# First raw Bass version of the whole pre-norm adjacency GNN kernel: five engine programs, hand-placed semaphores, two layers pipelined over sixteen groups of four batches

A Trainium2 kernel in raw Bass, reviewed for correctness before it was run.

## The reference

~~~python
import numpy as np
import jax
import jax.numpy as jnp
def _softmax(x, axis=-1):
    return jax.nn.softmax(x, axis=axis)
def _gelu(x):
    return jax.nn.gelu(x, approximate=True)
def _silu(x):
    return jax.nn.silu(x)
def _sigmoid(x):
    return jax.nn.sigmoid(x)
def _layernorm(x, axis=-1, eps=1e-05):
    m = jnp.mean(x, axis=axis, keepdims=True)
    v = jnp.var(x, axis=axis, keepdims=True)
    return (x - m) / jnp.sqrt(v + eps)
def _scatter_add(tgt, idx, src, axis=0):
    return tgt.at[idx].add(src)
def _segment_sum(src, seg, n):
    return jax.ops.segment_sum(src, seg, n)
kernel_name = 'mk_adj_preln_d1_adj_r2_ed9cec'
def setup_inputs(seed: int=0):
    np.random.seed(seed)
    _w = jnp.asarray
    def _rec_inputs():
        import jax
        import jax.numpy as jnp
        _gk = jax.random.key(seed)
        x = -0.0004039 + 1 * jax.random.normal(jax.random.fold_in(_gk, 1), (64, 128, 384), jnp.float32)
        _a = jax.random.bernoulli(jax.random.fold_in(_gk, 2), 0.015625, (64, 128, 128))
        _a = jnp.logical_or(_a, jnp.swapaxes(_a, -1, -2))
        _a = jnp.logical_or(_a, jnp.eye(128, dtype=bool))
        _af = _a.astype(jnp.float32)
        adj = _af
        return (x, adj)
    x, adj = _rec_inputs()
    def _L0_gnn_setup():
        import jax, jax.numpy as jnp
        import numpy as np
        B, S, H, L = (32, 256, 384, 2)
        def _layer_norm(z, a, b, eps=0.001):
            mu = jnp.mean(z, axis=-1, keepdims=True)
            sigma = jnp.std(z, axis=-1, keepdims=True, ddof=1)
            return (z - mu) / (sigma + eps) * a + b
        key = jax.random.key(seed)
        ks = jax.random.split(key, 6)
        hidden_state = jax.random.normal(ks[0], (B, S, H), dtype=jnp.float32)
        adjacency_matrix = (jax.random.uniform(ks[1], (B, S, S)) < 0.2).astype(jnp.float32)
        W_left = 0.05 * jax.random.normal(ks[2], (L, H, H), dtype=jnp.float32)
        W_right = 0.05 * jax.random.normal(ks[3], (L, H, H), dtype=jnp.float32)
        W_lin = 0.05 * jax.random.normal(ks[4], (L, H, H), dtype=jnp.float32)
        b_lin = jnp.zeros((L, H), dtype=jnp.float32)
        ln_a = jnp.ones((L, H), dtype=jnp.float32)
        ln_b = jnp.zeros((L, H), dtype=jnp.float32)
        return {'hidden_state': hidden_state, 'adjacency_matrix': adjacency_matrix, 'W_left': W_left, 'W_right': W_right, 'W_lin': W_lin, 'b_lin': b_lin, 'ln_a': ln_a, 'ln_b': ln_b}
    _L0_gnn_all = _L0_gnn_setup()
    _L0_gnn_in = {k: v for k, v in _L0_gnn_all.items() if k in ('W_left', 'W_right', 'W_lin', 'b_lin', 'ln_a', 'ln_b')}
    del _L0_gnn_all
    return {'x': x, 'adj': adj, 'L0_gnn_W_left': _L0_gnn_in['W_left'], 'L0_gnn_W_right': _L0_gnn_in['W_right'], 'L0_gnn_W_lin': _L0_gnn_in['W_lin'], 'L0_gnn_b_lin': _L0_gnn_in['b_lin'], 'L0_gnn_ln_a': _L0_gnn_in['ln_a'], 'L0_gnn_ln_b': _L0_gnn_in['ln_b']}
def reference(x, adj, L0_gnn_W_left, L0_gnn_W_right, L0_gnn_W_lin, L0_gnn_b_lin, L0_gnn_ln_a, L0_gnn_ln_b):
    import jax
    import jax.numpy as jnp
    def _L0_gnn_ref(hidden_state, adjacency_matrix, W_left, W_right, W_lin, b_lin, ln_a, ln_b):
        import jax, jax.numpy as jnp
        import numpy as np
        B, S, H, L = (32, 256, 384, 2)
        def _layer_norm(z, a, b, eps=0.001):
            mu = jnp.mean(z, axis=-1, keepdims=True)
            sigma = jnp.std(z, axis=-1, keepdims=True, ddof=1)
            return (z - mu) / (sigma + eps) * a + b
        temper = float(np.sqrt(H))
        adj = adjacency_matrix
        adj_tri = jnp.triu(adj, k=1)
        diag_mask = jnp.triu(adj, k=0) - adj_tri
        h = hidden_state
        for l in range(L):
            m_left = jnp.einsum('bsh,oh->bso', h, W_left[l])
            m_right = jnp.einsum('bsh,oh->bso', h, W_right[l])
            u_left = jnp.einsum('bih,bjh->bij', h, m_left) / temper
            u_right = jnp.einsum('bih,bjh->bij', h, m_right) / temper
            u = u_left * adj_tri + u_left * diag_mask + u_right * jnp.swapaxes(adj_tri, 1, 2)
            delta_exp_u = jnp.exp(u) * adj
            attention = delta_exp_u / (jnp.sum(delta_exp_u, axis=2, keepdims=True) + 1e-10)
            h_lin = jnp.einsum('bsh,oh->bso', h, W_lin[l]) + b_lin[l]
            ctx = jnp.matmul(attention, h_lin)
            h = jax.nn.relu(_layer_norm(ctx, ln_a[l], ln_b[l]))
        return h
    h = jnp.maximum(_layernorm(x, axis=-1), 0.0)
    x = x + _L0_gnn_ref(h, adj, L0_gnn_W_left, L0_gnn_W_right, L0_gnn_W_lin, L0_gnn_b_lin, L0_gnn_ln_a, L0_gnn_ln_b)
    return x
_drawn_inputs = setup_inputs
def setup_inputs(seed=0):
    import zlib
    import numpy as np
    out = dict(_drawn_inputs(seed))
    spreads = {'L0_gnn_b_lin': (0.0, 0.1), 'L0_gnn_ln_a': (1.0, 0.2), 'L0_gnn_ln_b': (0.0, 0.1)}
    factors = {}
    for name, (base, spread) in spreads.items():
        noise = np.random.default_rng([zlib.crc32(name.encode()), seed]).standard_normal(out[name].shape)
        drawn = base * np.exp(spread * noise) if base else spread * noise
        out[name] = jnp.asarray(drawn.astype(out[name].dtype))
    for name, factor in factors.items():
        out[name] = (out[name] * factor).astype(out[name].dtype)
    return out
~~~

## The kernel

A first version; none has passed the check yet.

The kernel layer-normalises x, runs two adjacency-masked attention layers and adds the residual, four batches at a time. Layer 1 of one group is interleaved with layer 0 of the next, so every engine always has work. Matmuls run in float32r on operands split into a high and a low part, with three products per contraction to keep near-fp32 accuracy. Softmax sums come from a ones column in `h_lin`, and the softmax division is folded into the layer norm's denominator.

~~~python
import concourse.bass as bass
from concourse import mybir
from contextlib import ExitStack
def adj_gnn_kernel(nc, x, adj, W_left, W_right, W_lin, b_lin, ln_a, ln_b, out):
    f32 = mybir.dt.float32
    f32r = mybir.dt.float32r
    ALU = mybir.AluOpType
    ACT = mybir.ActivationFunctionType
    BATCHES, S, H = x.shape
    LAYERS = W_left.shape[0]
    GROUP = 4
    GROUPS = BATCHES // GROUP
    PAIRS = GROUP // 2
    CH = H // 128
    COLS = GROUP * S
    HW = H + 2
    BLOCKS = 2 * CH
    HALF = BLOCKS // 2
    LAST = GROUPS - 1
    INV_TEMPER = 1.0 / float(H) ** 0.5
    DDOF = (H / (H - 1.0)) ** 0.5
    EPS_LN, EPS_IN, EPS_SUM = 1e-3, 1e-5, 1e-10
    PARTS = ((0, 0), (0, 1), (1, 0))
    def turn(layer, g):
        if layer == 0:
            return 0 if isinstance(g, int) and g == 0 else 2 * g - 1
        return 2 * GROUPS - 1 if isinstance(g, int) and g == LAST else 2 * g + 2
    x_g = x.rearrange("(g b) s h -> g s b h", b=GROUP)
    out_g = out.rearrange("(g b) s h -> g s b h", b=GROUP)
    adj_g = adj.rearrange("(g b) i j -> g i b j", b=GROUP)
    ctx = ExitStack()
    with ctx:
        def sb(name, shape, dt=f32):
            return ctx.enter_context(nc.sbuf_tensor(name, shape, dt))
        def sem(name):
            return ctx.enter_context(nc.semaphore(name))
        w_raw = sb("w_raw", [128, 2, CH, H])
        w_pair = [sb(f"w_pair{p}", [128, LAYERS, 2, CH, H], f32r) for p in range(2)]
        w_linT = [sb(f"w_linT{p}", [128, LAYERS, CH, H], f32r) for p in range(2)]
        bias_row = sb("bias_row", [128, LAYERS, H])
        a_row = sb("a_row", [128, H])
        b_row = sb("b_row", [128, H])
        a_col = sb("a_col", [128, CH])
        b_col = sb("b_col", [128, CH])
        ident = sb("ident", [128, 128])
        tri = sb("tri", [128, 2, 128])
        half_pow = sb("half_pow", [128, GROUP])
        neg_half_pow = sb("neg_half_pow", [128, GROUP])
        x_in = sb("x_in", [128, GROUP, H])
        x_res = sb("x_res", [128, GROUP, H])
        adj_in = sb("adj_in", [128, GROUP, 128])
        adjT = sb("adjT", [128, 2, GROUP, 128])
        mask = sb("mask", [128, 2, GROUP, 2, 128])
        hT = [[sb(f"hT{l}{p}", [128, CH, COLS], f32r) for p in range(2)] for l in range(LAYERS)]
        nT = [sb(f"nT{p}", [128, CH, GROUP, 2, 128], f32r) for p in range(2)]
        h_lin = [sb(f"h_lin{p}", [128, GROUP, HW], f32r) for p in range(2)]
        expT = [sb(f"expT{p}", [128, GROUP, 128], f32r) for p in range(2)]
        lin_full = sb("lin_full", [128, GROUP, H])
        hT_full = sb("hT_full", [128, 2, COLS])
        u_masked = sb("u_masked", [128, PAIRS, 2, 2, 128])
        u_sum = sb("u_sum", [128, PAIRS, 2, 128])
        e_full = sb("e_full", [128, PAIRS, 2, 128])
        em_full = sb("em_full", [128, PAIRS, 2, 128])
        xn = sb("xn", [128, GROUP, H])
        z = [sb(f"z{l}", [128, GROUP, H]) for l in range(LAYERS)]
        x_bn = sb("x_bn", [128, GROUP, 6])
        x_mv = sb("x_mv", [128, GROUP, 2])
        x_var = sb("x_var", [128, GROUP])
        x_rstd = sb("x_rstd", [128, GROUP])
        c_bn = sb("c_bn", [128, GROUP, 6])
        c_mv = sb("c_mv", [128, GROUP, 2])
        c_eps = sb("c_eps", [128, GROUP])
        c_std = sb("c_std", [128, GROUP])
        c_den = sb("c_den", [128, GROUP])
        c_inv = sb("c_inv", [128, GROUP])
        c_shift = sb("c_shift", [128, GROUP])
        bank = [ctx.enter_context(nc.psum_tensor(f"bank{i}", [128, COLS], f32)) for i in range(8)]
        project_bank = bank[0:3]
        linear_bank = bank[3:5]
        score_bank = bank[5:7]
        context_bank = bank[3:7]
        turn_bank = bank[7]
        raw_loaded = sem("raw_loaded")
        vec_loaded = sem("vec_loaded")
        pair_hi = sem("pair_hi")
        pair_lo = sem("pair_lo")
        linT_mm = sem("linT_mm")
        linT_hi = sem("linT_hi")
        linT_lo = sem("linT_lo")
        const_base = sem("const_base")
        const_ready = sem("const_ready")
        x_loaded = sem("x_loaded")
        xres_loaded = sem("xres_loaded")
        adj_loaded = sem("adj_loaded")
        out_stored = sem("out_stored")
        x_stats = sem("x_stats")
        x_moments = sem("x_moments")
        x_vareps = sem("x_vareps")
        x_scale = sem("x_scale")
        x_normed = sem("x_normed")
        adj_turned = sem("adj_turned")
        adj_copied = sem("adj_copied")
        mask_made = sem("mask_made")
        project_mm = sem("project_mm")
        project_hi = sem("project_hi")
        project_lo = sem("project_lo")
        linear_mm = sem("linear_mm")
        linear_full = sem("linear_full")
        linear_hi = sem("linear_hi")
        linear_lo = sem("linear_lo")
        score_mm = sem("score_mm")
        score_masked = sem("score_masked")
        score_sum = sem("score_sum")
        score_exp = sem("score_exp")
        exp_masked = sem("exp_masked")
        exp_hi = sem("exp_hi")
        exp_lo = sem("exp_lo")
        context_mm = sem("context_mm")
        ctx_stats = sem("ctx_stats")
        ctx_moments = sem("ctx_moments")
        ctx_std = sem("ctx_std")
        ctx_den = sem("ctx_den")
        ctx_inv = sem("ctx_inv")
        ctx_shift = sem("ctx_shift")
        ctx_normed = sem("ctx_normed")
        turn_mm = sem("turn_mm")
        turn_full = sem("turn_full")
        turn_hi = sem("turn_hi")
        turn_lo = sem("turn_lo")
        out_scaled = sem("out_scaled")
        out_shifted = sem("out_shifted")
        out_relu = sem("out_relu")
        out_done = sem("out_done")
        block = ctx.enter_context(nc.Block())
        MATS = 3 * LAYERS
        LINS = LAYERS
        def raw_source(n):
            if n < LINS:
                return W_lin[n]
            l, m = divmod(n - LINS, 2)
            return (W_left, W_right)[m][l]
        @block.sync
        def _(sp):
            def load_raw(n):
                sp.dma_start(w_raw[:, n % 2], raw_source(n).rearrange("(c p) h -> p c h", p=128)
                             ).then_inc(raw_loaded, 16)
            def load_x(g):
                sp.dma_start(x_in[:, :, :], x_g[g]).then_inc(x_loaded, 16)
            def load_adj(g):
                sp.dma_start(adj_in[:, :, :], adj_g[g]).then_inc(adj_loaded, 16)
            load_x(0)
            load_raw(0)
            load_raw(1)
            load_adj(0)
            with nc.allow_non_contiguous_dma("a few hundred words, once"):
                sp.dma_start(a_col[:, :], ln_a[0].rearrange("(c p) -> p c", p=128)).then_inc(vec_loaded, 16)
                sp.dma_start(b_col[:, :], ln_b[0].rearrange("(c p) -> p c", p=128)).then_inc(vec_loaded, 16)
            for l in range(LAYERS):
                sp.dma_start(bias_row[:, l], b_lin[l:l + 1, :].to_broadcast([128, H])).then_inc(vec_loaded, 16)
            sp.dma_start(a_row[:, :], ln_a[1:2, :].to_broadcast([128, H])).then_inc(vec_loaded, 16)
            sp.dma_start(b_row[:, :], ln_b[1:2, :].to_broadcast([128, H])).then_inc(vec_loaded, 16)
            for n in range(2, MATS):
                if n < LINS + 2:
                    sp.wait_ge(linT_mm, CH * (n - 1))
                else:
                    sp.wait_ge(pair_lo, n - 1 - LINS)
                load_raw(n)
            sp.wait_ge(x_normed, GROUP)
            load_x(1)
            def iteration(g, has_prev, has_next):
                if has_next:
                    sp.wait_ge(mask_made, 2 * (g + 1))
                    load_adj(g + 1)
                if has_prev:
                    sp.wait_ge(out_stored, 16 * (g - 1))
                    sp.dma_start(x_res[:, :, :], x_g[g - 1]).then_inc(xres_loaded, 16)
                if has_next and not (isinstance(g, int) and g + 2 > LAST):
                    sp.wait_ge(x_normed, GROUP * (g + 2))
                    load_x(g + 2)
                if has_prev:
                    sp.wait_ge(out_done, g)
                    sp.dma_start(out_g[g - 1], z[1][:, :, :]).then_inc(out_stored, 16)
            iteration(0, False, True)
            with sp.Fori(1, LAST - 3, 2) as g:
                iteration(g, True, True)
                iteration(g + 1, True, True)
            iteration(LAST - 2, True, True)
            iteration(LAST - 1, True, True)
            iteration(LAST, True, False)
            sp.wait_ge(out_stored, 16 * LAST)
            sp.dma_start(x_res[:, :, :], x_g[LAST]).then_inc(xres_loaded, 16)
            sp.wait_ge(out_done, GROUPS)
            sp.dma_start(out_g[LAST], z[1][:, :, :]).then_inc(out_stored, 16)
            sp.wait_ge(out_stored, 16 * GROUPS)
        @block.tensor
        def _(pe):
            def setup():
                pe.wait_ge(const_ready, 3)
                for n in range(LINS):
                    pe.wait_ge(raw_loaded, 16 * (n + 1))
                    for c in range(CH):
                        for o in range(CH):
                            mm = pe.transpose(bank[1 + CH * n + c][:, o * 128:(o + 1) * 128],
                                              w_raw[:, n % 2, o, c * 128:(c + 1) * 128], ident[:, :])
                        mm.then_inc(linT_mm, 1)
            def project(layer, g, k):
                t = turn(layer, g)
                m, c = divmod(k, CH)
                if k == 0:
                    pe.wait_ge(turn_lo, CH * (t + 1))
                if isinstance(t, int) and t == 0:
                    if k >= 3:
                        pe.wait_ge(project_lo, k - 2)
                    pe.wait_ge(pair_lo, 2 if m else 1)
                else:
                    pe.wait_ge(project_lo, BLOCKS * t + k - 2)
                n = 0
                for o in range(CH):
                    for ws, hs in PARTS:
                        mm = pe.matmul(project_bank[k % 3][:, :], w_pair[ws][:, layer, m, o, c * 128:(c + 1) * 128],
                                       hT[layer][hs][:, o, :], start=(n == 0), stop=(n == 3 * CH - 1))
                        n += 1
                mm.then_inc(project_mm, 1)
            def linear(layer, g):
                t = turn(layer, g)
                first = isinstance(t, int) and t == 0
                if first:
                    pe.wait_ge(linT_lo, LINS * CH)
                for b in range(GROUP):
                    if b >= 2:
                        pe.wait_ge(linear_full, GROUP * t + b - 1)
                    elif not first:
                        pe.wait_ge(ctx_normed, GROUP * (t - 1) + b + 1)
                    n = 0
                    for c in range(CH):
                        for hs, ws in PARTS:
                            mm = pe.matmul(linear_bank[b % 2][:, 0:H], hT[layer][hs][:, c, b * S:(b + 1) * S],
                                           w_linT[ws][:, layer, c, :], start=(n == 0), stop=(n == 3 * CH - 1))
                            n += 1
                    mm.then_inc(linear_mm, 1)
            def scores(layer, g):
                t = turn(layer, g)
                pe.wait_ge(project_lo, BLOCKS * (t + 1))
                for p in range(PAIRS):
                    if not (isinstance(t, int) and t == 0):
                        pe.wait_ge(ctx_normed, GROUP * (t - 1) + 3 + p)
                    for b in (2 * p, 2 * p + 1):
                        n = 0
                        for c in range(CH):
                            for hs, ns in PARTS:
                                mm = pe.matmul(score_bank[p][:, (b % 2) * 2 * S:(b % 2 + 1) * 2 * S],
                                               hT[layer][hs][:, c, b * S:(b + 1) * S],
                                               nT[ns][:, c, b, :, :].rearrange("p m i -> p (m i)"),
                                               start=(n == 0), stop=(n == 3 * CH - 1))
                                n += 1
                    mm.then_inc(score_mm, 1)
            def context(layer, g):
                t = turn(layer, g)
                for b in range(GROUP):
                    if b < 2:
                        pe.wait_ge(linear_full, GROUP * t + 3 + b)
                    else:
                        pe.wait_ge(score_masked, PAIRS * t + b - 1)
                    if b % 2 == 0:
                        pe.wait_ge(exp_lo, PAIRS * t + b // 2 + 1)
                    pe.wait_ge(linear_lo, GROUP * t + b + 1)
                    for n, (es, ls) in enumerate(PARTS):
                        w = HW if ls == 0 else H
                        mm = pe.matmul(context_bank[b][:, 0:w], expT[es][:, b, :], h_lin[ls][:, b, 0:w],
                                       start=(n == 0), stop=(n == 2))
                    mm.then_inc(context_mm, 1)
            def turnover(t, c, src):
                if c == 0 and not (isinstance(t, int) and t == 0):
                    pe.wait_ge(turn_full, CH * t)
                elif c > 0:
                    pe.wait_ge(turn_full, CH * t + c)
                for b in range(GROUP):
                    mm = pe.transpose(turn_bank[:, b * S:(b + 1) * S], src[:, b, c * 128:(c + 1) * 128], ident[:, :])
                mm.then_inc(turn_mm, 1)
            def turnover_x(g, c):
                if c == 0:
                    pe.wait_ge(x_normed, GROUP * (g + 1))
                    if not (isinstance(g, int) and g == 0):
                        pe.wait_ge(adj_copied, g)
                turnover(turn(0, g), c, xn)
            def turnover_z(g, c):
                if c == 0:
                    pe.wait_ge(ctx_normed, GROUP * (turn(0, g) + 1))
                turnover(turn(1, g), c, z[0])
            def adjacency(g, last_turnover):
                pe.wait_ge(turn_full, CH * (last_turnover + 1))
                pe.wait_ge(adj_loaded, 16 * (g + 1))
                for b in range(GROUP):
                    mm = pe.transpose(turn_bank[:, b * S:(b + 1) * S], adj_in[:, b, :], ident[:, :])
                mm.then_inc(adj_turned, 1)
            def iteration(g, has_prev, has_next):
                linear(0, g)
                scores(0, g)
                if has_prev:
                    for k in range(HALF):
                        project(1, g - 1, k)
                context(0, g)
                for k in range(HALF):
                    if has_prev:
                        project(1, g - 1, HALF + k)
                    if has_next:
                        turnover_x(g + 1, k)
                if has_prev:
                    linear(1, g - 1)
                    scores(1, g - 1)
                nxt = (0, g + 1) if has_next else (1, g)
                for k in range(HALF):
                    if has_next:
                        project(*nxt, k)
                    turnover_z(g, k)
                if not has_next:
                    for k in range(HALF):
                        project(*nxt, k)
                if has_prev:
                    context(1, g - 1)
                project(*nxt, HALF)
                if has_next:
                    adjacency(g + 1, turn(1, g))
                for k in range(HALF + 1, BLOCKS):
                    project(*nxt, k)
            setup()
            for c in range(CH):
                turnover_x(0, c)
            adjacency(0, 0)
            for k in range(BLOCKS):
                project(0, 0, k)
            iteration(0, False, True)
            with pe.Fori(1, LAST, 2) as g:
                iteration(g, True, True)
                iteration(g + 1, True, True)
            iteration(LAST, True, False)
            linear(1, LAST)
            scores(1, LAST)
            context(1, LAST)
        @block.scalar
        def _(act):
            def setup():
                for n in range(LINS):
                    for c in range(CH):
                        act.wait_ge(linT_mm, CH * n + c + 1)
                        act.activation(w_linT[0][:, n, c, :], bank[1 + CH * n + c][:, 0:H], ACT.Copy).then_inc(linT_hi, 1)
                for n in range(LINS, MATS):
                    l, m = divmod(n - LINS, 2)
                    act.wait_ge(raw_loaded, 16 * (n + 1))
                    act.activation(w_pair[0][:, l, m], w_raw[:, n % 2], ACT.Copy).then_inc(pair_hi, 1)
            def project(layer, g, k):
                t = turn(layer, g)
                m, c = divmod(k, CH)
                act.wait_ge(project_mm, BLOCKS * t + k + 1)
                act.activation(nT[0][:, c, :, m, :], project_bank[k % 3].rearrange("p (b i) -> p b i", b=GROUP),
                               ACT.Copy).then_inc(project_hi, 1)
            def linear(layer, g):
                t = turn(layer, g)
                for b in range(GROUP):
                    act.wait_ge(linear_full, GROUP * t + b + 1)
                    act.activation(h_lin[0][:, b, 0:H], lin_full[:, b, :], ACT.Copy).then_inc(linear_hi, 1)
            def exponent(layer, g, p):
                t = turn(layer, g)
                act.wait_ge(score_sum, PAIRS * t + p + 1)
                act.activation(e_full[:, p], u_sum[:, p], ACT.Exp).then_inc(score_exp, 1)
            def exponent_hi(layer, g, p):
                t = turn(layer, g)
                act.wait_ge(exp_masked, PAIRS * t + p + 1)
                act.activation(expT[0][:, 2 * p:2 * p + 2, :], em_full[:, p], ACT.Copy).then_inc(exp_hi, 1)
            def normalise(layer, g, b):
                t = turn(layer, g)
                if b == 0:
                    act.wait_ge(ctx_shift, t + 1)
                    if layer == 1 and not (isinstance(g, int) and g == 0):
                        act.wait_ge(out_stored, 16 * g)
                act.activation(z[layer][:, b, :], context_bank[b][:, 0:H], ACT.Identity,
                               bias=c_shift[:, b:b + 1], scale=c_inv[:, b:b + 1]).then_inc(ctx_normed, 1)
            def turnover(t, c, affine):
                act.wait_ge(turn_mm, CH * t + c + 1)
                slot = c % 2
                if c == 2 or not (isinstance(t, int) and t == 0):
                    act.wait_ge(turn_lo, CH * t + (0, -1, 1)[c])
                if affine:
                    act.activation(hT_full[:, slot], turn_bank[:, :], ACT.Relu, bias=b_col[:, c:c + 1],
                                   scale=a_col[:, c:c + 1]).then_inc(turn_full, 1)
                else:
                    act.activation(hT_full[:, slot], turn_bank[:, :], ACT.Relu).then_inc(turn_full, 1)
            def adjacency(g, slot):
                act.wait_ge(adj_turned, g + 1)
                act.activation(adjT[:, slot].rearrange("p b i -> p (b i)"), turn_bank[:, :], ACT.Copy).then_inc(adj_copied, 1)
            def iteration(g, slot, has_prev, has_next):
                linear(0, g)
                exponent(0, g, 0)
                exponent(0, g, 1)
                if has_prev:
                    project(1, g - 1, 0)
                exponent_hi(0, g, 0)
                exponent_hi(0, g, 1)
                if has_prev:
                    for k in range(1, HALF + 1):
                        project(1, g - 1, k)
                normalise(0, g, 0)
                normalise(0, g, 1)
                if has_next:
                    turnover(turn(0, g + 1), 0, False)
                normalise(0, g, 2)
                normalise(0, g, 3)
                for k in range(1, HALF):
                    if has_prev:
                        project(1, g - 1, HALF + k)
                    if has_next:
                        turnover(turn(0, g + 1), k, False)
                if has_prev:
                    linear(1, g - 1)
                    exponent(1, g - 1, 0)
                    exponent(1, g - 1, 1)
                nxt = (0, g + 1) if has_next else (1, g)
                if not has_next:
                    for k in range(HALF):
                        turnover(turn(1, g), k, True)
                project(*nxt, 0)
                if has_next:
                    turnover(turn(1, g), 0, True)
                if has_prev:
                    exponent_hi(1, g - 1, 0)
                    exponent_hi(1, g - 1, 1)
                for k in range(1, HALF):
                    project(*nxt, k)
                    if has_next:
                        turnover(turn(1, g), k, True)
                project(*nxt, HALF)
                if has_prev:
                    normalise(1, g - 1, 0)
                    normalise(1, g - 1, 1)
                if has_next:
                    adjacency(g + 1, 1 - slot)
                if has_prev:
                    normalise(1, g - 1, 2)
                    normalise(1, g - 1, 3)
                for k in range(HALF + 1, BLOCKS):
                    project(*nxt, k)
            act.wait_ge(vec_loaded, 16 * 6)
            setup()
            for c in range(CH):
                turnover(0, c, False)
            adjacency(0, 0)
            for k in range(BLOCKS):
                project(0, 0, k)
            iteration(0, 0, False, True)
            with act.Fori(1, LAST, 2) as g:
                iteration(g, 1, True, True)
                iteration(g + 1, 0, True, True)
            iteration(LAST, LAST % 2, True, False)
            linear(1, LAST)
            for p in range(PAIRS):
                exponent(1, LAST, p)
            for p in range(PAIRS):
                exponent_hi(1, LAST, p)
            for b in range(GROUP):
                normalise(1, LAST, b)
        @block.vector
        def _(dve):
            def setup():
                for n in range(LINS):
                    for c in range(CH):
                        dve.wait_ge(linT_hi, CH * n + c + 1)
                        dve.tensor_tensor(w_linT[1][:, n, c, :], bank[1 + CH * n + c][:, 0:H],
                                          w_linT[0][:, n, c, :].bitcast(f32), ALU.subtract).then_inc(linT_lo, 1)
                for n in range(LINS, MATS):
                    l, m = divmod(n - LINS, 2)
                    dve.wait_ge(pair_hi, n - LINS + 1)
                    dve.tensor_tensor(w_pair[1][:, l, m], w_raw[:, n % 2], w_pair[0][:, l, m].bitcast(f32),
                                      ALU.subtract).then_inc(pair_lo, 1)
            def project(layer, g, k):
                t = turn(layer, g)
                m, c = divmod(k, CH)
                dve.wait_ge(project_hi, BLOCKS * t + k + 1)
                dve.tensor_tensor(nT[1][:, c, :, m, :], project_bank[k % 3].rearrange("p (b i) -> p b i", b=GROUP),
                                  nT[0][:, c, :, m, :].bitcast(f32), ALU.subtract).then_inc(project_lo, 1)
            def linear(layer, g):
                t = turn(layer, g)
                def full(b):
                    dve.wait_ge(linear_mm, GROUP * t + b + 1)
                    dve.tensor_tensor(lin_full[:, b, :], linear_bank[b % 2][:, 0:H], bias_row[:, layer, :],
                                      ALU.add).then_inc(linear_full, 1)
                def low(b):
                    dve.wait_ge(linear_hi, GROUP * t + b + 1)
                    dve.tensor_tensor(h_lin[1][:, b, 0:H], lin_full[:, b, :], h_lin[0][:, b, 0:H].bitcast(f32),
                                      ALU.subtract).then_inc(linear_lo, 1)
                full(0)
                for b in range(1, GROUP):
                    full(b)
                    low(b - 1)
                low(GROUP - 1)
            def scores(layer, g, slot):
                t = turn(layer, g)
                for p in range(PAIRS):
                    dve.wait_ge(score_mm, PAIRS * t + p + 1)
                    if p == 0:
                        dve.wait_ge(mask_made, 2 * (g + 1))
                    dve.tensor_tensor(u_masked[:, p].rearrange("p b m i -> p (b m i)"), score_bank[p][:, :],
                                      mask[:, slot, 2 * p:2 * p + 2].rearrange("p b m i -> p (b m i)"),
                                      ALU.mult).then_inc(score_masked, 1)
                    dve.wait_ge(score_masked, PAIRS * t + p + 1)
                    dve.tensor_tensor(u_sum[:, p], u_masked[:, p, :, 0, :], u_masked[:, p, :, 1, :],
                                      ALU.add).then_inc(score_sum, 1)
            def context_stats(layer, g):
                t = turn(layer, g)
                for b in range(GROUP):
                    dve.wait_ge(context_mm, GROUP * t + b + 1)
                    dve.bn_stats(c_bn[:, b, :], context_bank[b][:, 0:H]).then_inc(ctx_stats, 1)
                    dve.tensor_scalar(c_eps[:, b:b + 1], context_bank[b][:, H:H + 1], EPS_SUM, EPS_LN,
                                      ALU.add, ALU.mult).then_inc(ctx_moments, 1)
                for b in range(GROUP):
                    dve.wait_ge(ctx_stats, GROUP * t + b + 1)
                    dve.bn_aggr(c_mv[:, b, :], c_bn[:, b, :]).then_inc(ctx_moments, 1)
            def context_scale(layer, g):
                t = turn(layer, g)
                dve.wait_ge(ctx_std, t + 1)
                dve.scalar_tensor_tensor(out=c_den[:, :], in0=c_std[:, :], scalar=DDOF, in1=c_eps[:, :],
                                         op0=ALU.mult, op1=ALU.add).then_inc(ctx_den, 1)
                dve.wait_ge(ctx_den, t + 1)
                dve.reciprocal(c_inv[:, :], c_den[:, :]).then_inc(ctx_inv, 1)
                dve.wait_ge(ctx_inv, t + 1)
                dve.scalar_tensor_tensor(out=c_shift[:, :], in0=c_mv[:, :, 0], scalar=-1.0, in1=c_inv[:, :],
                                         op0=ALU.mult, op1=ALU.mult).then_inc(ctx_shift, 1)
            def x_statistics(g):
                dve.wait_ge(x_loaded, 16 * (g + 1))
                for b in range(GROUP):
                    dve.bn_stats(x_bn[:, b, :], x_in[:, b, :]).then_inc(x_stats, 1)
                for b in range(GROUP):
                    dve.wait_ge(x_stats, GROUP * g + b + 1)
                    dve.bn_aggr(x_mv[:, b, :], x_bn[:, b, :]).then_inc(x_moments, 1)
                dve.wait_ge(x_moments, GROUP * (g + 1))
                dve.tensor_scalar(x_var[:, :], x_mv[:, :, 1], EPS_IN, None, ALU.add).then_inc(x_vareps, 1)
            def x_normalise(g):
                dve.wait_ge(x_scale, g + 1)
                for b in range(GROUP):
                    dve.tensor_scalar(xn[:, b, :], x_in[:, b, :], x_mv[:, b, 0:1], x_rstd[:, b:b + 1],
                                      ALU.subtract, ALU.mult).then_inc(x_normed, 1)
            def turnover(layer, t, c):
                slot = c % 2
                dve.wait_ge(turn_full, CH * t + c + 1)
                dve.tensor_copy(hT[layer][0][:, c, :], hT_full[:, slot]).then_inc(turn_hi, 1)
                dve.wait_ge(turn_hi, CH * t + c + 1)
                dve.tensor_tensor(hT[layer][1][:, c, :], hT_full[:, slot], hT[layer][0][:, c, :].bitcast(f32),
                                  ALU.subtract).then_inc(turn_lo, 1)
            def iteration(g, slot, has_prev, has_next):
                linear(0, g)
                scores(0, g, slot)
                if has_next:
                    x_statistics(g + 1)
                if has_prev:
                    project(1, g - 1, 0)
                    project(1, g - 1, 1)
                if has_next:
                    x_normalise(g + 1)
                if has_prev:
                    project(1, g - 1, 2)
                context_stats(0, g)
                if has_prev:
                    project(1, g - 1, HALF)
                context_scale(0, g)
                if has_next:
                    turnover(0, turn(0, g + 1), 0)
                for k in range(1, HALF):
                    if has_prev:
                        project(1, g - 1, HALF + k)
                    if has_next:
                        turnover(0, turn(0, g + 1), k)
                if has_prev:
                    linear(1, g - 1)
                    scores(1, g - 1, 1 - slot)
                nxt = (0, g + 1) if has_next else (1, g)
                if not has_next:
                    for k in range(HALF):
                        turnover(1, turn(1, g), k)
                for k in range(HALF):
                    project(*nxt, k)
                    if has_next:
                        turnover(1, turn(1, g), k)
                if has_prev:
                    context_stats(1, g - 1)
                project(*nxt, HALF)
                if has_prev:
                    context_scale(1, g - 1)
                for k in range(HALF + 1, BLOCKS):
                    project(*nxt, k)
            x_statistics(0)
            x_normalise(0)
            dve.wait_ge(vec_loaded, 16 * 6)
            setup()
            for c in range(CH):
                turnover(0, 0, c)
            for k in range(BLOCKS):
                project(0, 0, k)
            iteration(0, 0, False, True)
            with dve.Fori(1, LAST, 2) as g:
                iteration(g, 1, True, True)
                iteration(g + 1, 0, True, True)
            iteration(LAST, LAST % 2, True, False)
            linear(1, LAST)
            scores(1, LAST, LAST % 2)
            context_stats(1, LAST)
            context_scale(1, LAST)
        @block.gpsimd
        def _(pool):
            def setup():
                pool.memset(ident[:, :], 0.0).then_inc(const_base, 1)
                pool.memset(tri[:, :, :], INV_TEMPER).then_inc(const_base, 1)
                pool.memset(h_lin[0][:, :, H:HW].bitcast(f32), 0.0).then_inc(const_base, 1)
                pool.memset(half_pow[:, :], 0.5).then_inc(const_base, 1)
                pool.memset(neg_half_pow[:, :], -0.5).then_inc(const_base, 1)
                pool.wait_ge(const_base, 5)
                pool.affine_select(out=ident[:, :], in_=ident[:, :], compare_op=ALU.not_equal, fill=1.0,
                                   base=0, pattern=[[-1, 128]], channel_multiplier=1).then_inc(const_ready, 1)
                pool.memset(h_lin[0][:, :, H:H + 1].bitcast(f32), 1.0).then_inc(const_ready, 1)
                pool.affine_select(out=tri[:, 0, :], in_=tri[:, 0, :], compare_op=ALU.is_ge, fill=0.0,
                                   base=0, pattern=[[-1, 128]], channel_multiplier=1).then_inc(const_ready, 1)
                pool.affine_select(out=tri[:, 1, :], in_=tri[:, 1, :], compare_op=ALU.is_ge, fill=0.0,
                                   base=-1, pattern=[[1, 128]], channel_multiplier=-1).then_inc(const_ready, 1)
            def x_power(g):
                pool.wait_ge(x_vareps, g + 1)
                pool.tensor_tensor(x_rstd[:, :], x_var[:, :], neg_half_pow[:, :], ALU.pow).then_inc(x_scale, 1)
            def exponent(layer, g, slot):
                t = turn(layer, g)
                for p in range(PAIRS):
                    pool.wait_ge(score_exp, PAIRS * t + p + 1)
                    pool.tensor_tensor(em_full[:, p], e_full[:, p], adjT[:, slot, 2 * p:2 * p + 2, :],
                                       ALU.mult).then_inc(exp_masked, 1)
                for p in range(PAIRS):
                    pool.wait_ge(exp_hi, PAIRS * t + p + 1)
                    pool.tensor_tensor(expT[1][:, 2 * p:2 * p + 2, :], em_full[:, p],
                                       expT[0][:, 2 * p:2 * p + 2, :].bitcast(f32), ALU.subtract).then_inc(exp_lo, 1)
            def context_std(layer, g):
                t = turn(layer, g)
                pool.wait_ge(ctx_moments, 2 * GROUP * (t + 1))
                pool.tensor_tensor(c_std[:, :], c_mv[:, :, 1], half_pow[:, :], ALU.pow).then_inc(ctx_std, 1)
            def masks(g, slot):
                pool.wait_ge(adj_copied, g + 1)
                tri_of = [tri[:, m:m + 1, :].to_broadcast([128, GROUP, 128]) for m in range(2)]
                pool.tensor_tensor(mask[:, slot, :, 0, :], adjT[:, slot], tri_of[0], ALU.mult).then_inc(mask_made, 1)
                pool.tensor_tensor(mask[:, slot, :, 1, :], adj_in[:, :, :], tri_of[1], ALU.mult).then_inc(mask_made, 1)
            def finish(g):
                t = turn(1, g)
                pool.wait_ge(ctx_normed, GROUP * (t + 1))
                rows = [r[:, :].unsqueeze(1).to_broadcast([128, GROUP, H]) for r in (a_row, b_row)]
                pool.tensor_tensor(z[1][:, :, :], z[1][:, :, :], rows[0], ALU.mult).then_inc(out_scaled, 1)
                pool.wait_ge(out_scaled, g + 1)
                pool.tensor_tensor(z[1][:, :, :], z[1][:, :, :], rows[1], ALU.add).then_inc(out_shifted, 1)
                pool.wait_ge(out_shifted, g + 1)
                pool.tensor_scalar(z[1][:, :, :], z[1][:, :, :], 0.0, None, ALU.max).then_inc(out_relu, 1)
                pool.wait_ge(out_relu, g + 1)
                pool.wait_ge(xres_loaded, 16 * (g + 1))
                pool.tensor_tensor(z[1][:, :, :], z[1][:, :, :], x_res[:, :, :], ALU.add).then_inc(out_done, 1)
            def iteration(g, slot, has_prev, has_next):
                if has_next:
                    x_power(g + 1)
                exponent(0, g, slot)
                context_std(0, g)
                if has_prev:
                    exponent(1, g - 1, 1 - slot)
                    context_std(1, g - 1)
                if has_next:
                    masks(g + 1, 1 - slot)
                if has_prev:
                    finish(g - 1)
            setup()
            x_power(0)
            pool.wait_ge(const_ready, 4)
            masks(0, 0)
            iteration(0, 0, False, True)
            with pool.Fori(1, LAST, 2) as g:
                iteration(g, 1, True, True)
                iteration(g + 1, 0, True, True)
            iteration(LAST, LAST % 2, True, False)
            exponent(1, LAST, LAST % 2)
            context_std(1, LAST)
            finish(LAST)
_INS = ["x", "adj", "L0_gnn_W_left", "L0_gnn_W_right", "L0_gnn_W_lin", "L0_gnn_b_lin", "L0_gnn_ln_a", "L0_gnn_ln_b"]
_OUT = ((64, 128, 384), "float32")
def kernel(**inputs):
    import numpy as _np
    import concourse.bacc as _bacc
    from concourse import mybir as _mybir
    from concourse.bass_utils import run_bass_kernel_spmd as _run
    nc = _bacc.Bacc("TRN2", target_bir_lowering=False, num_devices=1)
    arrays, args = {}, []
    for name in _INS:
        a = _np.ascontiguousarray(inputs[name])
        arrays[f"in_{name}_dram"] = a
        args.append(nc.dram_tensor(f"in_{name}_dram", a.shape, _mybir.dt.from_np(a.dtype), kind="ExternalInput").ap())
    args.append(nc.dram_tensor("out_0_dram", _OUT[0], _mybir.dt.from_np(_np.dtype(_OUT[1])), kind="ExternalOutput").ap())
    adj_gnn_kernel(nc, *args)
    r = _run(nc, [arrays], core_ids=[0])
    return r.results[0]["out_0_dram"]
~~~

## The check

The check is the build for the chip, then a run in the instruction-level simulator with its race detector on. The run must end, and the outputs must be finite and agree with the reference within bounds. The ways it can end:

A. it passes
B. a data race: two accesses to the same memory (SBUF, PSUM or DRAM) that nothing orders, a PSUM bank conflict among them
C. a semaphore race: a wait that different increments can meet, or an increment or clear that is not ordered with a wait and can change what the wait sees
D. deadlock or hang: instructions wait on each other for ever, whether the build finds the cycle, the simulator stops, or the run times out
E. NaN or inf turns up in an output or on the way
F. wrong values: finite, but they differ from the reference by more than the check allows
G. a read of memory that was never written or still holds another tile's data, or an access out of bounds
H. the build refuses the kernel: no space, an operand or instruction that the hardware rules do not allow, or a check of the builder such as low-precision accumulation
I. the chip stops the program with an error

## The review, before the run

**Turn numbering.** `turn` orders the stages (0,0)=0, (0,1)=1, (1,0)=2, …, (0,15)=29, (1,14)=30, (1,15)=31. PE, ACT, DVE and Pool all walk the turns in that order. The compute loops cover g = 1..14. The SP loop covers 1..12, followed by three explicit calls. The counts agree.

**PSUM.**
- Project block B reuses the bank of B-3 and waits `project_lo >= B-2`, which is exact. DVE reads only after `project_hi`.
- Banks 3 to 6 serve linear, scores and context. `linear_full`, `score_masked` and `ctx_normed` guard each handover, with correct indices for b = 0..3.
- The setup transposes use banks 1 to 6. They are drained before `linT_lo >= 6` or the first `turn_lo`.
- Bank 7 alternates between turnovers and adjacency. In the last iteration `turnover_z` does not wait for `adj_copied`, but its `ctx_normed` wait follows ACT's adjacency copy in program order.

**SBUF reuse.**
- The `hT_full` thresholds 3t, 3t-1 and 3t+1 match the slot users.
- `nT` is rewritten only after `project_mm` of the next turn, which PE issues after the previous scores.
- `h_lin`, `expT`, `em_full`, `u_sum` and `c_inv` are each covered through the previous context or `ctx_normed`.
- `adjT` and `mask` slots are rewritten only after layer 1 of group g-1 has consumed them.
- Same-engine read-after-write pairs all carry a wait (`score_masked`, `turn_hi`, `ctx_den`, `out_scaled`).

**Deadlock.** Tracing iterations 0, a middle g and 15 gives no cycle. `x_power` needs only `x_statistics`, and the Pool result that DVE waits for before it, `mask_made` in `scores`, comes from `masks`, which Pool issues before that `x_power`. SP's `load_x(g + 2)` waits on a normalisation already reachable.

**Math.** Transposed scores, the two triangles, the ddof factor, `(sum + 1e-10) * 1e-3` and the affine terms match the reference. Column H is written by both 386-wide products. No unwritten column is read.

**Space.** SBUF comes to about 204,000 bytes per partition, under the roughly 208 KiB usable. PSUM is exactly eight banks. There are 51 semaphores.

**DMA semaphores.** `x_loaded`, `adj_loaded`, `xres_loaded` and `out_stored` each have at most one transfer in flight. The next transfer is issued only after the previous wait has been consumed. `vec_loaded` has six in flight, but every waiter asks for the full 96.

`raw_loaded` is different, and it is the place that deserves the least trust. SP issues `load_raw(0)` and `load_raw(1)` back to back. Both use `.then_inc(raw_loaded, 16)`, and nothing waits between them. PE then does `pe.wait_ge(raw_loaded, 16 * (n + 1))`, which is 16 for n = 0.

A DMA's sixteen increments come from engines that finish independently. Eight from load 0 and eight from load 1 also make 16. The Trainium skill's page "DMA: Bandwidth & Descriptors" describes this case: two transfers in flight on one semaphore let a partial wait pass early, and completion is not FIFO per issuing engine.

The pattern repeats. `load_raw(2)` needs only `linT_mm >= 3`, so it can be in flight while PE still waits for 32 on load 1. `load_raw(3)` can overlap load 2 while ACT waits for 48. The buffers themselves are protected against overwrite by `linT_mm` and `pair_lo`. What is ambiguous is which transfer met the wait. A detector that does not treat one queue's completions as ordered will report it. One semaphore per `w_raw` slot would remove the doubt, since a slot's next load is issued only after its previous contents are used.

**Remaining build doubts.** These are Pool `ALU.pow` in `tensor_tensor`, float32r outputs on Pool, and the f32 `memset` into `h_lin[0]` that a float32r matmul later reads. All look deliberate, and the even width 386 suits float32r. No shown rule forbids them.

Chances: A 35%, B 5%, C 42%, D 2%, E 1%, F 3%, G 2%, H 9%, I 1%.

Forecast: C

## The result

The version failed with a semaphore race.

~~~text
SemaphoreRace: PE (I-170) waits for semaphore $100 raw_loaded >= 16, which can be met by SP (I-53) (incremented it to 16) and also by SP (I-54) (incremented it to 32): on hardware the wait may pass after either.
~~~

## The repair

A later version passed the same check. Against the failing version:

~~~diff
--- before.py
+++ after.py
@@ -46,6 +46,7 @@
         tri = sb("tri", [128, 2, 128])
         half_pow = sb("half_pow", [128, GROUP])
         neg_half_pow = sb("neg_half_pow", [128, GROUP])
+        CONSTS = 4
         x_in = sb("x_in", [128, GROUP, H])
         x_res = sb("x_res", [128, GROUP, H])
         adj_in = sb("adj_in", [128, GROUP, 128])
@@ -80,7 +81,7 @@
         score_bank = bank[5:7]
         context_bank = bank[3:7]
         turn_bank = bank[7]
-        raw_loaded = sem("raw_loaded")
+        raw_loaded = [sem(f"raw_loaded{i}") for i in range(2)]
         vec_loaded = sem("vec_loaded")
         pair_hi = sem("pair_hi")
         pair_lo = sem("pair_lo")
@@ -129,7 +130,6 @@
         turn_lo = sem("turn_lo")
         out_scaled = sem("out_scaled")
         out_shifted = sem("out_shifted")
-        out_relu = sem("out_relu")
         out_done = sem("out_done")
         block = ctx.enter_context(nc.Block())
         MATS = 3 * LAYERS
@@ -143,7 +143,7 @@
         def _(sp):
             def load_raw(n):
                 sp.dma_start(w_raw[:, n % 2], raw_source(n).rearrange("(c p) h -> p c h", p=128)
-                             ).then_inc(raw_loaded, 16)
+                             ).then_inc(raw_loaded[n % 2], 16)
             def load_x(g):
                 sp.dma_start(x_in[:, :, :], x_g[g]).then_inc(x_loaded, 16)
             def load_adj(g):
@@ -195,9 +195,9 @@
         @block.tensor
         def _(pe):
             def setup():
-                pe.wait_ge(const_ready, 3)
+                pe.wait_ge(const_ready, CONSTS)
                 for n in range(LINS):
-                    pe.wait_ge(raw_loaded, 16 * (n + 1))
+                    pe.wait_ge(raw_loaded[n % 2], 16 * (n // 2 + 1))
                     for c in range(CH):
                         for o in range(CH):
                             mm = pe.transpose(bank[1 + CH * n + c][:, o * 128:(o + 1) * 128],
@@ -346,7 +346,7 @@
                         act.activation(w_linT[0][:, n, c, :], bank[1 + CH * n + c][:, 0:H], ACT.Copy).then_inc(linT_hi, 1)
                 for n in range(LINS, MATS):
                     l, m = divmod(n - LINS, 2)
-                    act.wait_ge(raw_loaded, 16 * (n + 1))
+                    act.wait_ge(raw_loaded[n % 2], 16 * (n // 2 + 1))
                     act.activation(w_pair[0][:, l, m], w_raw[:, n % 2], ACT.Copy).then_inc(pair_hi, 1)
             def project(layer, g, k):
                 t = turn(layer, g)
@@ -492,9 +492,12 @@
                     full(b)
                     low(b - 1)
                 low(GROUP - 1)
-            def scores(layer, g, slot):
+            def scores(layer, g, slot, x_next=None):
                 t = turn(layer, g)
                 for p in range(PAIRS):
+                    if p == 1 and x_next is not None:
+                        x_statistics(x_next)
+                        dve.wait_ge(x_stats, GROUP * (x_next + 1))
                     dve.wait_ge(score_mm, PAIRS * t + p + 1)
                     if p == 0:
                         dve.wait_ge(mask_made, 2 * (g + 1))
@@ -509,10 +512,11 @@
                 for b in range(GROUP):
                     dve.wait_ge(context_mm, GROUP * t + b + 1)
                     dve.bn_stats(c_bn[:, b, :], context_bank[b][:, 0:H]).then_inc(ctx_stats, 1)
+                dve.wait_ge(ctx_stats, GROUP * (t + 1))
+                for b in range(GROUP):
                     dve.tensor_scalar(c_eps[:, b:b + 1], context_bank[b][:, H:H + 1], EPS_SUM, EPS_LN,
                                       ALU.add, ALU.mult).then_inc(ctx_moments, 1)
                 for b in range(GROUP):
-                    dve.wait_ge(ctx_stats, GROUP * t + b + 1)
                     dve.bn_aggr(c_mv[:, b, :], c_bn[:, b, :]).then_inc(ctx_moments, 1)
             def context_scale(layer, g):
                 t = turn(layer, g)
@@ -528,8 +532,8 @@
                 dve.wait_ge(x_loaded, 16 * (g + 1))
                 for b in range(GROUP):
                     dve.bn_stats(x_bn[:, b, :], x_in[:, b, :]).then_inc(x_stats, 1)
-                for b in range(GROUP):
-                    dve.wait_ge(x_stats, GROUP * g + b + 1)
+            def x_moments_of(g):
+                for b in range(GROUP):
                     dve.bn_aggr(x_mv[:, b, :], x_bn[:, b, :]).then_inc(x_moments, 1)
                 dve.wait_ge(x_moments, GROUP * (g + 1))
                 dve.tensor_scalar(x_var[:, :], x_mv[:, :, 1], EPS_IN, None, ALU.add).then_inc(x_vareps, 1)
@@ -545,11 +549,18 @@
                 dve.wait_ge(turn_hi, CH * t + c + 1)
                 dve.tensor_tensor(hT[layer][1][:, c, :], hT_full[:, slot], hT[layer][0][:, c, :].bitcast(f32),
                                   ALU.subtract).then_inc(turn_lo, 1)
-            def iteration(g, slot, has_prev, has_next):
+            def finish(g):
+                dve.wait_ge(xres_loaded, 16 * (g + 1))
+                dve.wait_ge(out_shifted, g + 1)
+                dve.scalar_tensor_tensor(out=z[1][:, :, :], in0=z[1][:, :, :], scalar=0.0, in1=x_res[:, :, :],
+                                         op0=ALU.max, op1=ALU.add).then_inc(out_done, 1)
+            def iteration(g, slot, has_prev, has_next, has_finish=True):
                 linear(0, g)
-                scores(0, g, slot)
-                if has_next:
-                    x_statistics(g + 1)
+                if has_finish:
+                    finish(g - 2)
+                scores(0, g, slot, g + 1 if has_next else None)
+                if has_next:
+                    x_moments_of(g + 1)
                 if has_prev:
                     project(1, g - 1, 0)
                     project(1, g - 1, 1)
@@ -587,6 +598,8 @@
                 for k in range(HALF + 1, BLOCKS):
                     project(*nxt, k)
             x_statistics(0)
+            dve.wait_ge(x_stats, GROUP)
+            x_moments_of(0)
             x_normalise(0)
             dve.wait_ge(vec_loaded, 16 * 6)
             setup()
@@ -594,15 +607,19 @@
                 turnover(0, 0, c)
             for k in range(BLOCKS):
                 project(0, 0, k)
-            iteration(0, 0, False, True)
-            with dve.Fori(1, LAST, 2) as g:
-                iteration(g, 1, True, True)
-                iteration(g + 1, 0, True, True)
+            iteration(0, 0, False, True, False)
+            iteration(1, 1, True, True, False)
+            with dve.Fori(2, LAST - 1, 2) as g:
+                iteration(g, 0, True, True)
+                iteration(g + 1, 1, True, True)
+            iteration(LAST - 1, (LAST - 1) % 2, True, True)
             iteration(LAST, LAST % 2, True, False)
             linear(1, LAST)
+            finish(LAST - 1)
             scores(1, LAST, LAST % 2)
             context_stats(1, LAST)
             context_scale(1, LAST)
+            finish(LAST)
         @block.gpsimd
         def _(pool):
             def setup():
@@ -648,11 +665,6 @@
                 pool.tensor_tensor(z[1][:, :, :], z[1][:, :, :], rows[0], ALU.mult).then_inc(out_scaled, 1)
                 pool.wait_ge(out_scaled, g + 1)
                 pool.tensor_tensor(z[1][:, :, :], z[1][:, :, :], rows[1], ALU.add).then_inc(out_shifted, 1)
-                pool.wait_ge(out_shifted, g + 1)
-                pool.tensor_scalar(z[1][:, :, :], z[1][:, :, :], 0.0, None, ALU.max).then_inc(out_relu, 1)
-                pool.wait_ge(out_relu, g + 1)
-                pool.wait_ge(xres_loaded, 16 * (g + 1))
-                pool.tensor_tensor(z[1][:, :, :], z[1][:, :, :], x_res[:, :, :], ALU.add).then_inc(out_done, 1)
             def iteration(g, slot, has_prev, has_next):
                 if has_next:
                     x_power(g + 1)
@@ -667,7 +679,7 @@
                     finish(g - 1)
             setup()
             x_power(0)
-            pool.wait_ge(const_ready, 4)
+            pool.wait_ge(const_ready, CONSTS)
             masks(0, 0)
             iteration(0, 0, False, True)
             with pool.Fori(1, LAST, 2) as g:
~~~

## Which parts matter

Each of these was run through the same check:

- only the part of the repair at lines 515 to 532 (from `dve.wait_ge(ctx_stats, GROUP * t + b + 1)`) of the failing version: failed with a semaphore race, as before

## Why

**The lines at fault.** All six weight loads increment one semaphore: `).then_inc(raw_loaded, 16)`. SP issues `load_raw(0)` and `load_raw(1)` back to back, with no wait between them. They fill the two slots of `w_raw`. PE then waits with `pe.wait_ge(raw_loaded, 16 * (n + 1))`, which is 16 for n = 0, before it transposes slot 0.

**How the message arises.** The message names two SP increments on `raw_loaded`, one taking it to 16 and the next to 32. These fit loads 0 and 1, the first two on that semaphore. Nothing orders load 1's increment behind PE's wait for 16.

A count of 16 therefore does not say that load 0 has landed. Each transfer has 128 partitions outermost and raises the semaphore in pieces from its DMA engines. Eight pieces from each load already make 16.

**The same weakness further on.** The tool names only the first wait, but the code repeats the pattern.
- `load_raw(2)` needs only `linT_mm >= 3`, so it can be in flight while PE waits for 32.
- `load_raw(3)` needs `linT_mm >= 6`, so it can overlap load 2 while ACT waits for 48.
- Loads 4 and 5 need `pair_lo` of 1 and 2, so each can overlap the load before it.

**What removes it.** `raw_loaded = [sem(f"raw_loaded{i}") for i in range(2)]` gives each slot its own semaphore. The increment becomes `raw_loaded[n % 2]`, and the PE and ACT waits become `16 * (n // 2 + 1)`. Each semaphore then carries three loads, one at a time:

| Semaphore | Waits | What holds back the next load |
|---|---|---|
| 0 | PE 16, ACT 32, ACT 48 | load 2: `linT_mm >= 3`; load 4: `pair_lo >= 1` |
| 1 | PE 16, ACT 32, ACT 48 | load 3: `linT_mm >= 6`; load 5: `pair_lo >= 2` |

Each of those conditions can be met only after the earlier wait on the same semaphore has passed. No later load can supply part of an earlier count. This cures the fault, because the wait now really means that its slot has landed. SP's existing waits were already sufficient and did not change.

**What has nothing to do with this message.** These parts do not touch `raw_loaded`:
- the move of the ReLU and residual add from Pool to DVE, with `out_relu` dropped and the DVE loop split again;
- the split of `x_moments_of` out of `x_statistics`, and the call of `x_statistics` inside `scores`;
- the regrouped `ctx_stats` and `x_stats` waits.

The run of only the part at lines 515 to 532 failed with a semaphore race as before. That part lies in the DVE statistics code.

**What is not settled.** The per-slot semaphores alone were not run. PE's wait on `const_ready` also rose from 3 to 4, the full count of its four Pool increments. The tool printed one race, so nothing shows whether the old 3, or any other wait in the failing version, would have been reported next.

## On a chip

It could do harm: PE may pass the wait while part of load 0 is still in flight and transpose stale bytes of `w_raw` into `w_linT`, giving wrong values with no error. This rests on the Trainium skill's page "DMA: Bandwidth & Descriptors", which reports stale partitions on trn2 when two DMAs in flight shared one semaphore. This kernel was not run on a chip.

## The review in hindsight

The review was right. The step that decided it was asking, for each DMA semaphore, how many transfers can be in flight while someone waits for less than the full count. That cleared `x_loaded`, `adj_loaded`, `xres_loaded`, `out_stored` and the full-count wait on `vec_loaded`. It left `raw_loaded`, with "Eight from load 0 and eight from load 1 also make 16". The remedy it proposed, one semaphore per `w_raw` slot, is the one in the repair.

There is a gap. The review does not discuss `pe.wait_ge(const_ready, 3)`, a partial count out of four Pool increments, nor the per-batch DVE waits on `ctx_stats` and `x_stats` for b = 0 to 2, which also ask for less than the four increments already issued. The repair raised all of these to full counts, and no run shows whether the old values mattered.

The build doubts it listed are answered by the later version, which kept Pool `ALU.pow`, the float32r outputs and the f32 `memset` into `h_lin[0]`, and passed.

## What to carry to other kernels

For each DMA semaphore, list, for every wait, the transfers that can have been issued before it passes, and compare the wait's value with the value the semaphore reaches when all of them, earlier ones included, have completed. A wait for less than that value can be met by the wrong transfer if nothing waits for the earlier transfer before the later one is issued, even when one engine issued them in order. In a double-buffered load, give each slot its own semaphore, and check that the next load on it is issued only after the previous wait on it has passed. Protecting the buffer against overwriting is needed as well, but does not by itself do this: here `linT_mm` and `pair_lo` guarded the slots, and the count was still ambiguous.
